# A change to a kernel

A Trainium2 kernel in Tile for eight cores. Each change is traced through the code before it is run; then its result is given, and at the end why.

## The inputs

From the reference program:

~~~python
kernel_name = 'mk_xattn_seq_d1_seqx_r2_9a43aa'
~~~

The reference program's inputs, by name, type and shape, before any split over the cores:

~~~text
x: bfloat16 [8, 512, 1024]
ctx_2048: bfloat16 [8, 512, 1024]
mask_Bx1xSxS2_ff0: bfloat16 [8, 1, 512, 512]
L0_xattn_Wq: bfloat16 [1024, 1024]
L0_xattn_bq: bfloat16 [1024]
L0_xattn_Wk: bfloat16 [1024, 256]
L0_xattn_bk: bfloat16 [256]
L0_xattn_Wv: bfloat16 [1024, 256]
L0_xattn_bv: bfloat16 [256]
L0_xattn_Wo: bfloat16 [1024, 1024]
L0_xattn_bo: bfloat16 [1024]
L0_xattn_gamma: bfloat16 [1024]
L0_xattn_beta: bfloat16 [1024]
~~~

## The kernel

This version passes the check below. Parts that the changes do not touch are left out, as marked.

~~~python
import concourse.bass as bass
import concourse.tile as tile
from concourse import mybir
from concourse.libnrt import (
    PhysicalAddress,
    get_dma_mask_from_physical,
    logical_to_physical_core_id,
)
from concourse.masks import make_identity
from contextlib import ExitStack
F32 = mybir.dt.float32
I32 = mybir.dt.int32
BF16 = mybir.dt.bfloat16
ACT = mybir.ActivationFunctionType
ALU = mybir.AluOpType
AX = mybir.AxisListType
ENG = mybir.EngineType
CORES = ("core_a", "core_b", "hbm")
def input_shard_spec():
    return {
        "x": (CORES, None, None),
        "ctx_2048": (CORES, None, None),
        "mask_Bx1xSxS2_ff0": (CORES, None, None, None),
    }
def kernel(tc, ins, outs):
# ... lines 26 to 35 left out
    SCALE = 1.0 / (32.0 ** 0.5)
    EPS = 1e-6
    outer, es = ExitStack(), ExitStack()
    P1 = outer.enter_context(tc.sbuf_pool(name="persist", bufs=1))
    with es:
        WK = es.enter_context(tc.sbuf_pool(name="work", bufs=2))
        PT = es.enter_context(tc.sbuf_pool(name="ptp", bufs=10))
        PS_S = es.enter_context(tc.psum_pool(name="ps_s", bufs=3))
        PS_M = es.enter_context(tc.psum_pool(name="ps_m", bufs=2))
        xT = P1.tile([128, 8, 512], BF16, name="xT")
        cT = P1.tile([128, 8, 512], BF16, name="cT")
        wq = P1.tile([128, 8, 1024], BF16, name="wq")
        wk = P1.tile([128, 8, 256], BF16, name="wk")
        wv = P1.tile([128, 8, 256], BF16, name="wv")
        wo = P1.tile([128, 8, 1024], BF16, name="wo")
        qT = P1.tile([128, 8, 512], BF16, name="qT")
        kT = P1.tile([128, 2, 512], BF16, name="kT")
        v1 = P1.tile([128, 4, 8, 33], BF16, name="v1")
        em = P1.tile([128, 4, 512], BF16, name="em")
        xr = P1.tile([128, 4, 1024], BF16, name="xr")
        brow = P1.tile([10, 128], BF16, name="brow")
        bqk = P1.tile([128, 10], F32, name="bqk")
        bqt, bkt = bqk[:, 0:8], bqk[:, 8:10]
        bvb = P1.tile([128, 256], BF16, name="bvb")
        bob = P1.tile([128, 1024], BF16, name="bob")
        gab = P1.tile([128, 1024], BF16, name="gab")
        beb = P1.tile([128, 1024], BF16, name="beb")
        ident = P1.tile([128, 128], BF16, name="ident")
        recip = P1.tile([128, 4, 32], F32, name="recip")
        nhalf = P1.tile([128, 1], F32, name="nhalf")
        arena = P1.tile([128, 28, 1024], BF16, name="arena")
        wqr = arena[:, 0:8, :]
        mk = arena[:, 8:10, :].rearrange("p a n -> p (a n)").rearrange("p (c l) -> p c l", c=4)
        cnt = P1.tile([128, 3], F32, name="cnt")
        csum = P1.tile([128, 1], F32, name="csum")
        good1 = P1.tile([128, 128], F32, name="good1")
        good = P1.tile([128, 129], BF16, name="good")
        mine = P1.tile([128, 1], F32, name="mine")
        every = P1.tile([16, 8, 1], F32, name="every")
        ones = P1.tile([128, 128], BF16, name="ones")
        bads = P1.tile([16, 4, 1], F32, name="bads")
        badi = P1.tile([16, 1], I32, name="badi")
        zm = arena[:, 10:12, :].rearrange("p a n -> p (a n)").rearrange("p (c l) -> p c l", c=4)
        ident_s = P1.tile([128, 128], BF16, name="ident_s")
        mk3 = P1.tile([128, 4, 128], BF16, name="mk3")
        zero = P1.tile([128, 512], BF16, name="zero")
# ... lines 82 to 85 left out
        def wview(W, c0, c1, b0=0, b1=8):
            return W[b0 * 128:b1 * 128, c0:c1].rearrange("(b p) n -> p b n", p=128)
# ... lines 88 to 116 left out
        def misc(dt=F32, n=512):
            if bank[0] == "s":
                return PS_S.tile([128, 2 * n], dt, name="spt", tag="sp")[:, 0:n]
            return PS_M.tile([128, n], dt, name="misc", tag="misc")
        bps = []
        def bias_t():
            bps.append(misc(BF16, 1024))
            nc.tensor.transpose(bps[0][:, 0:10], brow[:], ident[0:10, 0:10])
        def bias_c():
            nc.vector.tensor_copy(out=bqk[:], in_=bps[0][:, 0:10])
        def mask_exp(l0, l1):
            nc.scalar.activation(em[:, :, l0:l1], mk[:, :, l0:l1], ACT.Exp)
        def perm_q(a, b0, b1, engs):
            B = slice(b0, b1)
            src = wqr[:, B, a * 512:(a + 1) * 512].rearrange("p b (g j d) -> p b g j d", g=4, j=4)
            dst = wq[:, B, a * 512:(a + 1) * 512].rearrange("p b (j g d) -> p b g j d", g=4, j=4)
            for j in range(4):
                if engs[j] == "act":
                    nc.scalar.copy(dst[:, :, :, j, :], src[:, :, :, j, :])
                else:
                    eng = nc.vector if engs[j] == "dve" else nc.gpsimd
                    eng.tensor_copy(out=dst[:, :, :, j, :], in_=src[:, :, :, j, :])
        def evict_bias(dst, src, b, eng):
            if eng == "act":
                nc.scalar.activation(dst, src, ACT.Identity, bias=b, scale=1.0)
            else:
                nc.vector.tensor_scalar(out=dst, in0=src, scalar1=b, scalar2=None, op0=ALU.add)
        kps = {}
        def proj_k(a, c0, c1):
            kps[a, c0] = ps = misc()
            for b in range(8):
                nc.tensor.matmul(ps[:, 0:c1 - c0], wk[:, b, a * 128:(a + 1) * 128], cT[:, b, c0:c1],
                                 start=b == 0, stop=b == 7)
        def evict_k(a, c0, c1):
            nc.vector.tensor_scalar(out=kT[:, a, c0:c1], in0=kps[a, c0][:, 0:c1 - c0],
                                    scalar1=bkt[:, a:a + 1], scalar2=None, op0=ALU.add)
        qps = {}
        def proj_q(lc, a, j):
            L = slice(lc * 128, (lc + 1) * 128)
            if j == (0 if lc or a else -4):
                qps[lc, a] = misc()
            bs = range(8)
            if not lc and not a:
                bs, j = (range(6), j + 4) if j < 0 else (range(6, 8), j)
            for b in bs:
                nc.tensor.matmul(qps[lc, a][:, j * 128:(j + 1) * 128],
                                 wq[:, b, a * 512 + j * 128:a * 512 + (j + 1) * 128], xT[:, b, L],
                                 start=b == 0 and (j == 0 or bs == range(8)),
                                 stop=b == 7 and (j == 3 or bs == range(8)))
        def evict_q(lc, a):
            L = slice(lc * 128, (lc + 1) * 128)
            nc.vector.tensor_tensor(out=qT[:, a * 4:a * 4 + 4, L],
                                    in0=qps[lc, a][:].rearrange("p (j l) -> p j l", j=4),
                                    in1=bqt[:, a * 4:a * 4 + 4].unsqueeze(2).to_broadcast([128, 4, 128]),
                                    op=ALU.add)
        vps = {}
        def proj_v(c):
            vps[c] = ps = misc()
            for b in range(8):
                nc.tensor.matmul(ps[:, 0:256], cT[:, b, c * 128:(c + 1) * 128], wv[:, b, :], start=b == 0, stop=b == 7)
        def evict_v(c):
            nc.vector.tensor_tensor(out=v1[:, c, :, 0:32], in0=vps[c][:, 0:256].rearrange("p (g d) -> p g d", d=32),
                                    in1=bvb[:].rearrange("p (g d) -> p g d", d=32), op=ALU.add)
        pts = {}
        sps = {}
        def burst(k, gp=None):
            lc, a, c = bursts[k]
            L = slice(lc * 128, (lc + 1) * 128)
            gps_ = range(2) if gp is None else [gp]
            if 0 in gps_:
                pts[lc, a, c] = PT.tile([128, 4, 512], BF16, name="pt", tag="pt")
            for h in gps_:
                sps[k, h] = PS_S.tile([128, 1024], F32, name="sp", tag="sp")
# ... lines 190 to 196 left out
        def expo(k, g):
            nc.scalar.activation(pts[bursts[k]][:, 2 * g:2 * g + 2, :].rearrange("p g n -> p (g n)"), sps[k, g][:],
                                 ACT.Exp, scale=SCALE)
        def mult(k, eng, g0=0, g1=4):
            lc, a, c = bursts[k]
            L = slice(lc * 128, (lc + 1) * 128)
            v = pts[lc, a, c][:, g0:g1, :].rearrange("p g (j l) -> p (g j) l", j=4)
            e = em[:, c, L].unsqueeze(1).to_broadcast([128, 4 * (g1 - g0), 128])
            eng.tensor_tensor(out=v, in0=v, in1=e, op=ALU.mult)
        os_, pvs = {}, {}
        def pv(lc, a, gp, half):
            if half == 0:
                pvs[lc, a, gp] = misc()
            ps = pvs[lc, a, gp]
            g = gp * 2 + half
            for j in range(4):
                hh = half * 4 + j
                for c in range(4):
                    nc.tensor.matmul(ps[:, hh * 33:hh * 33 + 33],
                                     pts[lc, a, c][:, g, j * 128:(j + 1) * 128], v1[:, c, a * 4 + g, :],
                                     start=c == 0, stop=c == 3)
        def pv_last(gp, c0, c1):
            if c0 == 0:
                pvs[3, 1, gp] = misc()
            for hh in range(8):
                g, j = gp * 2 + hh // 4, hh % 4
                for c in range(c0, c1):
                    nc.tensor.matmul(pvs[3, 1, gp][:, hh * 33:hh * 33 + 33],
                                     pts[3, 1, c][:, g, j * 128:(j + 1) * 128], v1[:, c, 4 + g, :],
                                     start=c == 0 and hh == 0, stop=c == 3 and hh == 7)
        def otr_last(gp):
            tps[3, 1, gp] = tp = misc(BF16, 1024)
            for b in range(2):
                nc.tensor.transpose(tp[:, b * 128:(b + 1) * 128],
                                    os_[3][:, 512 + (gp * 2 + b) * 128:512 + (gp * 2 + b + 1) * 128], ident[:])
        def evict_t_last(gp):
            if 3 not in oTs:
                oTs[3] = WK.tile([128, 8, 128], BF16, name="oT", tag="oT")
            nc.scalar.copy(oTs[3][:, 4 + gp * 2:6 + gp * 2, :].rearrange("p b l -> p (b l)"),
                           tps[3, 1, gp][:, 0:256])
        def resid_pe(lc, n):
            ops[lc, n] = misc()
            nc.tensor.matmul(ops[lc, n][:], ident[:], xr[:, lc, n * 512:(n + 1) * 512], start=True, stop=False)
        def stat_pe(lc, n):
            if lc not in sts:
                sts[lc] = WK.tile([128, 2, 6], F32, name="st", tag="st")
            nc.vector.bn_stats(out=sts[lc][:, n, :], in_=ops[lc, n][:])
        nbs = {}
        def nbias(lc):
            nbs[lc] = WK.tile([128, 1], F32, name="nb", tag="nb")
            nc.vector.tensor_scalar(out=nbs[lc][:], in0=mvs[lc][:, 0:1], scalar1=rss[lc][:], scalar2=-1.0,
                                    op0=ALU.mult, op1=ALU.mult)
        def norm_act(lc, n):
            if n == 0:
                yos[lc] = WK.tile([128, 1024], BF16, name="yo", tag="yo", bufs=4)
            nc.scalar.activation(yos[lc][:, n * 512:(n + 1) * 512], ops[lc, n][:], ACT.Identity, bias=nbs[lc][:],
                                 scale=rss[lc][:])
        def center_last(n):
            N = slice(n * 512, (n + 1) * 512)
            if n == 0:
                yos[3] = WK.tile([128, 1024], BF16, name="yo", tag="yo", bufs=4)
                ys[3] = WK.tile([128, 1024], BF16, name="y", tag="y")
            nc.vector.scalar_tensor_tensor(out=ys[3][:, N], in0=ops[3, n][:], scalar=mvs[3][:, 0:1], in1=gab[:, N],
                                           op0=ALU.subtract, op1=ALU.mult)
        def affine_last(n):
            N = slice(n * 512, (n + 1) * 512)
            nc.vector.scalar_tensor_tensor(out=yos[3][:, N], in0=ys[3][:, N], scalar=rss[3][:], in1=beb[:, N],
                                           op0=ALU.mult, op1=ALU.add)
        def filler():
            nc.tensor.matmul(misc()[:], zero[:, 0:128], zero[:], start=True, stop=True)
        def evict_o(lc, a, gp):
            if lc not in os_:
                os_[lc] = WK.tile([128, 1024], BF16, name="o", tag="o")
            h0 = a * 16 + gp * 8
            pvv = pvs[lc, a, gp][:, 0:264].rearrange("p (h e) -> p h e", e=33)
            nc.vector.reciprocal(recip[:, lc, h0:h0 + 8], pvv[:, :, 32])
            nc.vector.tensor_tensor(out=os_[lc][:, h0 * 32:(h0 + 8) * 32].rearrange("p (h d) -> p h d", d=32),
                                    in0=pvv[:, :, 0:32],
                                    in1=recip[:, lc, h0:h0 + 8].unsqueeze(2).to_broadcast([128, 8, 32]),
                                    op=ALU.mult)
        oTs, ys, sts, tps = {}, {}, {}, {}
        def otr(lc, a):
            tps[lc, a] = tp = misc(BF16, 1024)
            for b in range(4):
                nc.tensor.transpose(tp[:, b * 128:(b + 1) * 128],
                                    os_[lc][:, a * 512 + b * 128:a * 512 + (b + 1) * 128], ident[:])
        def evict_t(lc, a):
            if lc not in oTs:
                oTs[lc] = WK.tile([128, 8, 128], BF16, name="oT", tag="oT")
            nc.vector.tensor_copy(out=oTs[lc][:, a * 4:a * 4 + 4, :].rearrange("p b l -> p (b l)"),
                                  in_=tps[lc, a][:, 0:512])
        ops = {}
        def oproj(lc, n, b0):
            N = slice(n * 512, (n + 1) * 512)
            if b0 == 0 and lc < 2:
                ops[lc, n] = misc()
            for b in range(b0, b0 + 2):
                nc.tensor.matmul(ops[lc, n][:], oTs[lc][:, b, :], wo[:, b, N], start=b == 0 and lc < 2, stop=b == 7)
        def resid(lc, n):
            N = slice(n * 512, (n + 1) * 512)
            if lc not in ys:
                ys[lc] = WK.tile([128, 1024], BF16, name="y", tag="y")
                sts[lc] = WK.tile([128, 2, 6], F32, name="st", tag="st")
            nc.vector.tensor_tensor(out=ys[lc][:, N], in0=ops[lc, n][:], in1=xr[:, lc, N], op=ALU.add)
        def stat(lc, n):
            nc.vector.bn_stats(out=sts[lc][:, n, :], in_=ys[lc][:, n * 512:(n + 1) * 512])
        mvs, ves, rss, yos = {}, {}, {}, {}
        def aggr(lc):
            mvs[lc] = WK.tile([128, 2], F32, name="mv", tag="mv")
            ves[lc] = WK.tile([128, 1], F32, name="ve", tag="ve")
            nc.vector.bn_aggr(out=mvs[lc][:], in_=sts[lc][:].rearrange("p a b -> p (a b)"))
            nc.vector.tensor_scalar(out=ves[lc][:], in0=mvs[lc][:, 1:2], scalar1=EPS, scalar2=None, op0=ALU.add)
        def rstd(lc):
            rss[lc] = WK.tile([128, 1], F32, name="rs", tag="rs")
            nc.gpsimd.tensor_tensor(out=rss[lc][:], in0=ves[lc][:], in1=nhalf[:], op=ALU.pow)
        def norm(lc):
            yos[lc] = WK.tile([128, 1024], BF16, name="yo", tag="yo", bufs=4)
            nc.vector.tensor_scalar(out=yos[lc][:], in0=ys[lc][:], scalar1=mvs[lc][:, 0:1], scalar2=rss[lc][:],
                                    op0=ALU.subtract, op1=ALU.mult)
        def scale_g(lc, eng):
            eng.tensor_tensor(out=yos[lc][:], in0=yos[lc][:], in1=gab[:], op=ALU.mult)
        def shift_b(lc, eng):
            eng.tensor_tensor(out=yos[lc][:], in0=yos[lc][:], in1=beb[:], op=ALU.add)
        def guard_m(i):
            op0, lim = [(ALU.is_gt, -200.0), (ALU.is_lt, -80.0), (ALU.is_gt, 16.0)][i]
            nc.vector.tensor_scalar(out=zm, in0=mk, scalar1=lim, scalar2=0.0, op0=op0, op1=ALU.add,
                                    accum_out=cnt[:, i:i + 1])
        def guard_mc():
            nc.vector.tensor_reduce(out=csum[:], in_=cnt[:], op=ALU.add, axis=AX.X)
            nc.vector.tensor_scalar(out=good[:, 128:129], in0=csum[:], scalar1=2048.0, scalar2=None, op0=ALU.is_equal)
        def guard_r(h0, h1):
            r = recip[:].rearrange("p c h -> p (c h)")[:, h0:h1]
            nc.vector.tensor_scalar(out=good1[:, h0:h1], in0=r, scalar1=2.0 ** -60, scalar2=None, op0=ALU.is_ge)
            nc.vector.scalar_tensor_tensor(out=good[:, h0:h1], in0=r, scalar=2.0 ** 60, in1=good1[:, h0:h1],
                                           op0=ALU.is_le, op1=ALU.mult)
        gps = []
        def guard_mm():
            gps.append(misc())
            nc.tensor.matmul(gps[0][:, 0:129], ones[:], good[:], start=True, stop=True)
        def guard_sum():
            nc.vector.tensor_reduce(out=mine[:], in_=gps[0][:, 0:129], op=ALU.add, axis=AX.X)
        def guard_send():
            cc = coll["cc"]
            cc.remote_dma_broadcast_einops(every[:], mine[0:16, :], remote_sem=cc.sems[8], repeat="R p f -> S p R f")
        def guard_all():
            coll["cc"].wait_inc(coll["cc"].sems[8], 16, acquire=[every[:]])
            for n in (4, 2, 1):
                src = every if n == 4 else bads
                nc.gpsimd.tensor_tensor(out=bads[:, 0:n, :], in0=src[:, 0:n, :], in1=src[:, n:2 * n, :], op=ALU.add)
            nc.gpsimd.tensor_scalar(out=badi[:], in0=bads[:, 0, :], scalar1=-1.0, scalar2=8.0 * 128 * 129, op0=ALU.mult,
                                    op1=ALU.add)
        def sent():
            cc = coll["cc"]
            for arm in tc.SwitchCoreId([ENG.Pool], n=256):
                rank = arm.logical % 8
                if rank != 0:
                    root = logical_to_physical_core_id(arm.logical - rank, arm.node_id_4, trn_type="TRN2")
                    cc.wait_inc(cc.sems[9], 8 * bin(get_dma_mask_from_physical(arm.pa.phys, root)).count("1"),
                                block_collective=True, acquire_for_writing=[yos[c][:] for c in range(4)])
        coll = {}
        def send(lc, half=None):
            yo = yos[lc]
            cc = coll["cc"]
            R = slice(lc * 128, (lc + 1) * 128)
            if lc < 2:
                parts = [(lc, 0, 1024)]
            elif lc == 2:
                parts = [(2, 0, 512), (3, 512, 1024)]
            else:
                parts = [(4 + i, i * 256, i * 256 + 256) for i in range(4)]
            now = parts if half is None else parts[2 * half:2 * half + 2]
            for arm in tc.SwitchCoreId([ENG.Pool, ENG.SP], n=256):
                rank = arm.logical % 8
                root = logical_to_physical_core_id(arm.logical - rank, arm.node_id_4, trn_type="TRN2")
                if rank != 0:
                    pa = PhysicalAddress.from_phys(root, node_id=arm.node_id_4)
                    slot = (rank - 1) * 4 + lc
                    mask_bits = get_dma_mask_from_physical(arm.pa.phys, root)
                    for s, c0, c1 in now:
                        cc.remote_dma(
                            arena[:, slot, c0:c1], yo[:, c0:c1], remote_sem=cc.sems[s], pid=pa.pnc,
                            routing_id=pa.rid, dma_engine_mask=mask_bits, local_sem=cc.sems[9])
                else:
                    inc = 0
                    for r in range(1, 8):
                        src = logical_to_physical_core_id(arm.logical + r, arm.node_id_4, trn_type="TRN2")
                        inc += bin(get_dma_mask_from_physical(src, root)).count("1")
                    if lc == 0:
                        cc.wait_entry_barrier(synchronizes=[arena[:]])
                    c0, c1 = now[0][1], now[-1][2]
                    nc.sync.dma_start(out=out[0, R, c0:c1], in_=yo[:, c0:c1])
                    for s, c0, c1 in parts if half != 0 else []:
                        av = arena[:].rearrange("p (r c) n -> p r c n", c=4)[:, :, lc, c0:c1]
                        cc.wait_inc(cc.sems[s], inc, acquire=[av])
                        nc.sync.dma_start(out=out[1:8, R, c0:c1].rearrange("r p f -> p r f"), in_=av)
        units = [(0, 0), (1, 0), (0, 1), (1, 1), (2, 0), (2, 1), (3, 0), (3, 1)]
        bursts = [(lc, a, c) for lc, a in units for c in range(4)]
        pos = {u: i for i, u in enumerate(units)}
        LAST = 31
        todo = {}
        POOLX = {1, 2, 12, 13, 16, 18, 21, 24, 25}
        POOLN = {0}
        PEM = {31}
        PRIO = {
}
        def op(key, eng, dur, deps, prio, f, *args, take=None, give=None):
            todo[key] = dict(key=key, eng=eng, dur=dur, deps=deps, prio=prio + PRIO.get(key, 0.0), f=f, args=args, take=take, give=give)
        def scores(k):
            return [("s", k, 0), ("s", k, 1)] if k in PEM else [("s", k)]
        def masked(k):
            return [("e", k, 0), ("e", k, 1)] if k in PEM else [("x", k)]
        arrive = {"cT0": 3.5, "wk": 4.9, "br": 4.5, "wq0": 7.4, "x0": 8.3, "wq1": 9.1, "cT1": 10.0, "mk0": 10.45,
                  "cT2": 12.25, "x1": 13.35, "wv": 15.0, "bvb": 15.2, "mk1": 15.7, "wqB": 18.8, "x2": 20.6, "mk2": 21.8,
                  "xr": 25.0, "bo": 25.8, "wo": 32.2, "gam": 33.0, "be": 33.8, "mk3": 34.3}
        for a in range(2):
            for p, (c0, c1) in enumerate([(0, 128), (128, 256), (256, 512)]):
                dep = ["bt"] if p or a else []
                op(("k", a, p), "pe", 0.45 if p < 2 else 0.95, ["cT%d" % p, "wk"] + dep, -30 + p, proj_k, a, c0, c1,
                   take="m")
                op(("ke", a, p), "dve", 0.26 if p < 2 else 0.39, [("k", a, p), "bc"], 0, evict_k, a, c0, c1, give=1)
        op("bt", "pe", 0.06, ["br"], -31, bias_t, take="m")
        op("bc", "dve", 0.07, ["bt"], -1, bias_c, give=1)
        for c in range(4):
            op(("v", c), "pe", 1.05, ["wv", ("s", 0), "cT%d" % min(c, 2)], -20, proj_v, c, take="m")
            op(("ve", c), "dve", 0.34, [("v", c), "bvb"], 0.5, evict_v, c, give=1)
        op(("p", 0, 0), "dve", 1.2, ["wq0"], 0.2, perm_q, 0, 0, 6, ["dve"] * 4)
        op(("p", 0, 1), "dve", 0.45, ["wq1"], 0.2, perm_q, 0, 6, 8, ["dve"] * 4)
        op(("p", 1, 0), "dve", 0.81, ["wqB"], 0.6, perm_q, 1, 0, 4, ["dve"] * 4)
        op(("p", 1, 1), "dve", 0.81, ["wqB"], 0.6, perm_q, 1, 4, 8, ["dve"] * 4)
        for i, (l0, l1) in enumerate([(0, 128), (128, 256), (256, 512)]):
            op(("mc", i), "act", 1.0 if i == 2 else 0.6, ["mk%d" % i], 1.5 + 4 * i, mask_exp, l0, l1)
        for u, (lc, a) in enumerate(units):
            for j in range(0 if u else -4, 4):
                first = j == (0 if u else -4)
                op(("q", lc, a, j), "pe", 0.53 if u else 0.4 if j < 0 else 0.13,
                   ["x%d" % min(lc, 2), ("p", a, 0)] + ([("p", a, 1)] if j >= 0 else []) +
                   ([] if first else [("q", lc, a, j - 1)]),
                   4 * u - 2 if u else -25, proj_q, lc, a, j, take="m" if first else None)
            op(("qe", lc, a), "dve", 0.6, [("q", lc, a, 3), "bc"], 0, evict_q, lc, a, give=1)
            last = u == 7
            for c in range(4):
                k = 4 * u + c
                prev = scores(k - 1)[-1:] if k else []
                dep = [("qe", lc, a), ("ke", a, min(c, 2))]
                if k in PEM:
                    for g in range(2):
                        op(("s", k, g), "pe", 0.95, dep + ["mk3"] + (scores(k)[:1] if g else prev), 0, burst, k, g,
                           take="s")
                else:
                    op(("s", k), "pe", 0.47, dep + prev, 0, burst, k, take="s")
                for g in range(2):
                    op(("e", k, g), "act", 0.902,
                       [scores(k)[g if k in PEM else 0]] + ([("e", k, g - 1)] if g else []) +
                       ([("w", k - 10)] if k >= 10 and g == 0 else []), k, expo, k, g, give="s")
                if k == 31:
                    for gp in range(2):
                        if k not in PEM:
                            op(("x", k, gp), "dve", 0.6, [("e", k, gp), ("mc", 2)], -0.4, mult, k, nc.vector,
                               2 * gp, 2 * gp + 2)
                        op(("pv", lc, a, gp, 0), "pe", 0.6, masked(28) + masked(29) + masked(30), 31 + gp / 2.0,
                           pv_last, gp, 0, 3, take="m")
                        op(("pv", lc, a, gp, 1), "pe", 0.19,
                           [("e" if k in PEM else "x", k, gp), ("pv", lc, a, gp, 0)], -3, pv_last, gp, 3, 4)
                        op(("oe", lc, a, gp), "dve", 0.58, [("pv", lc, a, gp, 1)], -2, evict_o, lc, a, gp, give=1)
                        op(("t", lc, a, gp), "pe", 0.13, [("oe", lc, a, gp)], -3, otr_last, gp, take="m")
                        op(("te", lc, a, gp), "act", 0.27, [("t", lc, a, gp)], -3, evict_t_last, gp, give=1)
                    continue
                if k not in PEM:
                    xe, xd, xv = ("pool", 4.0, nc.gpsimd) if k in POOLX else ("dve", 1.13, nc.vector)
                    op(("x", k), xe, xd, [("e", k, 1), ("mc", min(lc, 2))], 1 + k / 1000.0, mult, k, xv)
            for gp in range(0 if last else 2):
                for h in range(2):
                    op(("pv", lc, a, gp, h), "pe", 0.41,
                       [d for c in range(4) for d in masked(4 * u + c)] + [("ve", c) for c in range(4)] +
                       ([("pv", lc, a, gp, 0)] if h else []), 4 * u + 5 + gp / 2.0,
                       pv, lc, a, gp, h, take=None if h else "m")
                op(("oe", lc, a, gp), "dve", 0.58, [("pv", lc, a, gp, 1)], 0, evict_o, lc, a, gp, give=1)
            if last:
                continue
            op(("t", lc, a), "pe", 0.31, [("oe", lc, a, 0), ("oe", lc, a, 1)], 4 * u + 6, otr, lc, a, take="m")
            op(("te", lc, a), "dve", 0.33, [("t", lc, a)], -0.5, evict_t, lc, a, give=1)
        for lc in range(4):
            ub = pos[lc, 1]
            op(("xa", lc), "pool", 2.07, ["xr", "bo"], 3 + lc, lambda lc: nc.gpsimd.tensor_tensor(
                out=xr[:, lc, :], in0=xr[:, lc, :], in1=bob[:], op=ALU.add), lc)
        for lc in range(2):
            ub = pos[lc, 1]
            for n in range(2):
                for b in range(0, 8, 2):
                    op(("o", lc, n, b), "pe", 0.53,
                       [("te", lc, 0), ("te", lc, 1)] +
                       ([("o", lc, n, b - 2)] if b else [("o", lc, 0, 6)] if n else []),
                       4 * ub + 8 + n / 10.0, oproj, lc, n, b, take=None if b else "m")
                op(("y", lc, n), "dve", 0.6, [("o", lc, n, 6), ("xa", lc)], -0.2, resid, lc, n, give=1)
                op(("st", lc, n), "dve", 0.6, [("y", lc, n)], 0.9, stat, lc, n)
            op(("ag", lc), "dve", 0.28, [("st", lc, 0), ("st", lc, 1)], 0.9, aggr, lc)
            op(("rs", lc), "pool", 0.51, [("ag", lc)], 0, rstd, lc)
            op(("nm", lc), "dve", 0.45, [("rs", lc)], 0.9, norm, lc)
        for n in range(2):
            op(("r", 2, n), "pe", 0.27, [("xa", 2), ("te", 2, 0)] + ([("o", 2, 0, 6)] if n else []), 30.6 + n / 10.0,
               resid_pe, 2, n, take="m")
            for b in range(0, 8, 2):
                op(("o", 2, n, b), "pe", 0.53, [("te", 2, 0), ("te", 2, 1), ("o", 2, n, b - 2) if b else ("r", 2, n)],
                   30.6 + n / 10.0, oproj, 2, n, b)
            op(("st", 2, n), "dve", 0.6, [("o", 2, n, 6)], 0.9, stat_pe, 2, n)
            op(("nm", 2, n), "act", 0.665, [("nb", 2), ("o", 2, n, 6)] + ([("nm", 2, 0)] if n else []), 40 + n,
               norm_act, 2, n, give=1)
        op(("ag", 2), "dve", 0.28, [("st", 2, 0), ("st", 2, 1)], 0.9, aggr, 2)
        op(("rs", 2), "pool", 0.51, [("ag", 2)], 0, rstd, 2)
        op(("nb", 2), "dve", 0.13, [("rs", 2)], 0.5, nbias, 2)
        for lc in range(3):
            nm = [("nm", lc)] if lc < 2 else [("nm", 2, 0), ("nm", 2, 1)]
            e, ev, ed = ("pool", nc.gpsimd, 2.07) if lc in POOLN else ("dve", nc.vector, 0.6)
            op(("ga", lc), e, ed, nm + ["gam"], 0.9, scale_g, lc, ev)
            op(("be", lc), e, ed, [("ga", lc), "be"], 0.9, shift_b, lc, ev)
            op(("sd", lc), "pool", 0.3, [("be", lc)], 0, send, lc)
        for n in range(2):
            op(("r", 3, n), "pe", 0.27, [("xa", 3), ("te", 3, 0)], 32, resid_pe, 3, n, take="m")
            for b in range(0, 8, 2):
                dep = [("o", 3, n, b - 2)] if b else [("r", 3, n)]
                op(("o", 3, n, b), "pe", 0.53, dep + [("te", 3, 0) if b < 4 else ("te", 3, 1, b // 2 - 2)],
                   32 if b < 4 else -2, oproj, 3, n, b)
            op(("st", 3, n), "dve", 0.6, [("o", 3, n, 6)], -1, stat_pe, 3, n)
        op(("ag", 3), "dve", 0.28, [("st", 3, 0), ("st", 3, 1)], 0, aggr, 3)
        op(("rs", 3), "pool", 0.51, [("ag", 3)], 0, rstd, 3)
        for n in range(2):
            op(("nm", 3, n), "dve", 0.66, [("ag", 3), "gam"] + ([("af", 3, 0)] if n else []), 0.5 + n, center_last, n)
            op(("af", 3, n), "dve", 0.66, [("nm", 3, n), ("rs", 3), "be"], n, affine_last, n)
            op(("sd", 3, n), "pool", 0.3, [("af", 3, n)] + ([("sd", 3, 0)] if n else []), 0, send, 3, n)
        for i in range(3):
            op(("g", i), "dve", 1.14, ["mk2", ("x", 9)], 1.3, guard_m, i)
        op("g4", "dve", 0.27, [("g", i) for i in range(3)], 1.3, guard_mc)
        op("gr", "dve", 0.41, [("oe", lc, a, gp) for lc in range(3) for a in range(2) for gp in range(2)], 1.03,
           guard_r, 0, 96)
        op("gl", "dve", 0.31, [("oe", 3, a, gp) for a in range(2) for gp in range(2)], -0.5, guard_r, 96, 128)
        op("gm", "pe", 0.15, ["gl", "gr", "g4"], -3, guard_mm, take="m")
        op("gs", "dve", 0.25, ["gm"], -0.5, guard_sum, give=1)
        op("gb", "pool", 0.3, [("sd", 2), "gs"], 0, guard_send)
        op("ga", "pool", 0.3, ["gb", ("sd", 3, 1)], 0, guard_all)
        op("ds", "pool", 0.3, ["ga"], 0, sent)
        end = dict(arrive)
        LAT = {"pe": 0.2, "act": 0.15, "dve": 0.15, "pool": 0.15}
        COLS = {"k": 1024, "v": 2048, "q": 1024, "s": 512, "pv": 528, "t": 512, "o": 1024, "r": 512}
# ... lines 540 to 542 left out
        order = []
# ... lines 544 to 546 left out
        def bank_of(key):
            n = {"q": 3, "pv": 4, "o": 3, "r": 3}.get(key[0]) if type(key) is tuple else None
            return (("o",) if key[0] == "r" else (key[0],)) + tuple(key[1:n]) if n else key
        succ, left, cand_of = {}, {}, {e: [] for e in busy}
        for o in todo.values():
            deps = []
            for d in o["deps"]:
                if type(d) is tuple and d[0] == "w":
                    deps += [("pv",) + bursts[d[1]][:2] + (gp, 1) for gp in range(2)]
                else:
                    deps.append(d)
# ... lines 558 to 562 left out
        def release(o):
            at = 0.0
            for d in o["deps"]:
                src = eng_of.get(d)
                lag = LAT.get(src, 0.0) if src != o["eng"] else 0.13 if src == "dve" else 0.0
                at = max(at, end[d] + lag)
            o["at"] = at
            cand_of[o["eng"]].append(o)
# ... lines 571 to 574 left out
        TINY = 1e-6
        while todo:
# ... lines 577 to 581 left out
            for e in ("act", "pool", "dve", "pe"):
# ... lines 583 to 586 left out
                if e == "pe":
                    tailed = scores(LAST)[-1] not in todo or scores(0)[0] in todo
                    s = [o for o in cand if o["take"] == "s"]
                    if s:
# ... lines 591 to 593 left out
                        else:
                            cand = [o for o in cand if o["take"] != "s"]
                    nm = free["m"] + (free["s"] if tailed else 0)
                    cand = [o for o in cand if o["take"] != "m" or
                            (nm >= 1 and (tailed or not open_m or o["key"][0] not in "qor"))]
                if not cand:
                    nxt += [o["at"] for o in cand_of[e] if o["at"] > t + TINY]
                    if e == "pe":
                        while recent and recent[0][0] < t - 3.4:
                            recent.pop(0)
                        few = t < 5 or sum(r[1] for r in recent) < 4300
                        if few and t > 0.8 and ("st", 3, 1) in todo and nm >= 1:
                            order.append(dict(f=filler, args=(), key="f", pool="m" if free["m"] else "s"))
                            busy["pe"] = t + (0.34 if t > 5 else 0.46)
                            recent.append((t, 512))
                            nxt.append(busy["pe"])
                        else:
                            nxt.append(t + 0.06 if t > 0.8 else 0.82)
                    continue
                o = min(cand, key=lambda o: o["prio"])
                key = o["key"]
                del todo[key]
                cand_of[e].remove(o)
                end[key] = busy[e] = t + o["dur"]
                nxt.append(busy[e])
                order.append(o)
                for x in succ.get(key, []):
                    left[x["key"]] -= 1
                    if not left[x["key"]]:
                        release(x)
                        nxt.append(max(x["at"], t + 0.02))
                if e == "pe":
                    recent.append((t, COLS.get(key[0], 128)))
                    if key[0] in "qor" and key[0] != "r" or key[:2] == ("r", 2):
                        (open_m.discard if key[3:] in ((3,), (6,)) and (key[0] == "q") == (key[3] == 3)
                         else open_m.add)(bank_of(key))
                if o["take"] == "s":
                    free["s"] -= 3 - len(o["args"])
                elif o["take"] == "m":
                    o["pool"] = held_in[bank_of(key)] = "m" if free["m"] > 0 else "s"
                    free[o["pool"]] -= 1
                if o["give"]:
                    what = "s" if o["give"] == "s" else [held_in[bank_of(d)] for d in o["deps"] if bank_of(d) in held_in][0]
                    gives.append((end[key] + 0.15, what))
                    nxt.append(end[key] + 0.15)
            t = max(t + 0.005, min(nxt))
            assert t < 400, len(todo)
        with tc.manual_schedule(engines={ENG.PE, ENG.DVE, ENG.Activation, ENG.Pool}):
            for o in order:
                if o["key"] == ("sd", 0):
                    coll["cc"] = es.enter_context(
                        tc.collective(replica_groups=[list(range(8))], shared_outs=[arena[:], every[:]], sems=10))
                bank[0] = o.get("pool", "m")
                o["f"](*o["args"])
    with outer:
        bad = nc.values_load(badi[0:1, 0:1], min_val=-8 * 128 * 129, max_val=8 * 128 * 129)
        with tc.If(bad != 0, preferred_fallthrough_block=False):
            inner = ExitStack()
            with inner:
                W = inner.enter_context(tc.sbuf_pool(name="slow", bufs=2))
                PA = inner.enter_context(tc.psum_pool(name="slow_a", bufs=2))
                PB = inner.enter_context(tc.psum_pool(name="slow_b", bufs=2))
                PC = inner.enter_context(tc.psum_pool(name="slow_c", bufs=2))
                full = [arena[:, 0:8, :], arena[:, 8:16, :], arena[:, 16:24, :], wq[:]]
                yo = xT[:].rearrange("p (c t) n -> p c (t n)", c=4)
                for lc in range(4):
                    L = slice(lc * 128, (lc + 1) * 128)
                    mrow = W.tile([128, 512], BF16, name="mrow", tag="mrow")
                    nc.sync.dma_start(out=mrow[:], in_=mask[0, 0, L, :])
                    ao = W.tile([128, 1024], BF16, name="ao", tag="ao")
                    for h in range(32):
                        a, g, j = h // 16, h // 4 % 4, h % 4
                        r = slice(32 * g, 32 * g + 32)
                        sp = PA.tile([128, 512], F32, name="ssp", tag="ssp")
                        nc.tensor.matmul(sp[:], qT[r, a * 4 + j, L], kT[r, a, :], start=True, stop=True)
                        t = W.tile([128, 512], F32, name="ts", tag="ts")
                        nc.vector.scalar_tensor_tensor(out=t[:], in0=sp[:], scalar=SCALE, in1=mrow[:], op0=ALU.mult,
                                                       op1=ALU.add)
                        mx = W.tile([128, 1], F32, name="mx", tag="mx")
                        nc.vector.tensor_reduce(out=mx[:], in_=t[:], op=ALU.max, axis=AX.X)
                        nc.vector.tensor_scalar(out=t[:], in0=t[:], scalar1=mx[:], scalar2=None, op0=ALU.subtract)
                        p = W.tile([128, 512], BF16, name="p", tag="p")
                        nc.scalar.activation(p[:], t[:], ACT.Exp)
                        tp = PB.tile([128, 512], BF16, name="stp", tag="stp")
                        for c in range(4):
                            nc.tensor.transpose(tp[:, c * 128:(c + 1) * 128], p[:, c * 128:(c + 1) * 128], ident[:])
                        pT = W.tile([128, 512], BF16, name="pT", tag="pT")
                        nc.vector.tensor_copy(out=pT[:], in_=tp[:])
                        pvp = PC.tile([128, 512], F32, name="spv", tag="spv")
                        for c in range(4):
                            nc.tensor.matmul(pvp[:, 0:33], pT[:, c * 128:(c + 1) * 128], v1[:, c, a * 4 + g, :],
                                             start=c == 0, stop=c == 3)
                        rc = W.tile([128, 1], F32, name="rc", tag="rc")
                        nc.vector.reciprocal(rc[:], pvp[:, 32:33])
                        nc.vector.tensor_scalar(out=ao[:, h * 32:(h + 1) * 32], in0=pvp[:, 0:32], scalar1=rc[:],
                                                scalar2=None, op0=ALU.mult)
                    aT = W.tile([128, 8, 128], BF16, name="aT", tag="aT")
                    for hf in range(2):
                        tp = PB.tile([128, 512], BF16, name="stp", tag="stp")
# ... lines 693 to 696 left out
                    y = W.tile([128, 1024], F32, name="sy", tag="sy")
                    st = W.tile([128, 2, 6], F32, name="sst", tag="sst")
                    for n in range(2):
                        N = slice(n * 512, (n + 1) * 512)
                        op_ = PA.tile([128, 512], F32, name="ssp", tag="ssp")
                        for b in range(8):
                            nc.tensor.matmul(op_[:], aT[:, b, :], wo[:, b, N], start=b == 0, stop=b == 7)
                        nc.vector.tensor_tensor(out=y[:, N], in0=op_[:], in1=xr[:, lc, N], op=ALU.add)
                        nc.vector.bn_stats(out=st[:, n, :], in_=y[:, N])
                    mv = W.tile([128, 2], F32, name="smv", tag="smv")
                    rs = W.tile([128, 1], F32, name="srs", tag="srs")
                    nc.vector.bn_aggr(out=mv[:], in_=st[:].rearrange("p a b -> p (a b)"))
                    nc.vector.tensor_scalar(out=rs[:], in0=mv[:, 1:2], scalar1=EPS, scalar2=None, op0=ALU.add)
                    nc.gpsimd.tensor_tensor(out=rs[:], in0=rs[:], in1=nhalf[:], op=ALU.pow)
                    nc.vector.tensor_scalar(out=y[:], in0=y[:], scalar1=mv[:, 0:1], scalar2=rs[:], op0=ALU.subtract,
                                            op1=ALU.mult)
                    nc.vector.tensor_tensor(out=y[:], in0=y[:], in1=gab[:], op=ALU.mult)
                    nc.vector.tensor_tensor(out=yo[:, lc, :], in0=y[:], in1=beb[:], op=ALU.add)
                with tc.collective(replica_groups=[list(range(8))], shared_outs=[arena[:], wq[:]], sems=4) as cc:
                    for lc in range(4):
                        cc.remote_dma_broadcast_einops(full[lc], yo[:, lc, :], remote_sem=cc.sems[lc],
                                                       repeat="R p f -> S p R f")
                    for lc in range(4):
                        cc.wait_inc(cc.sems[lc], 16, acquire=[full[lc]])
                for lc in range(4):
                    nc.sync.dma_start(out=out[:, lc * 128:(lc + 1) * 128, :].rearrange("r p f -> p r f"), in_=full[lc])
~~~

## The check

Each version is built for the chip and then run in the instruction-level simulator with its race detector on. The run must end, and the outputs must be finite and agree with the reference within bounds. A version can fail by a data race, a semaphore race, a deadlock, NaN or inf, wrong values, a read of memory that it has not written, or a refusal by the build. The simulator fills memory that was never written with NaN and refuses most reads of bytes that still belong to an earlier tile. Tile gives a tile its slot at its first write; tiles of one tag take their slots in the order in which the code first writes them, while other ready work may be reordered; a deadlock over slots is found when the kernel is built. The race detector takes semaphore waits and drains, with what follows from them, as order. Queue order serves between TensorE's matmuls and transposes, except in the row-tile case below; on another engine it does not order a compute instruction's write after an earlier compute instruction's read, whatever the distance. It also counts as data races, when nothing orders them, two engines on one PSUM bank and 32-partition quadrant, reads included; two matmuls from different row tiles of one tiling mode into one bank and quadrant; and two Pool instructions in which different Q7 cores both read or both write the same 16 partitions, the cores being counted from each operand's start partition. A wait on an engine's compute instruction covers its earlier compute instructions. Most reads of SBUF or PSUM bytes last written under another tensor's name are refused, padding included.

## Change 1, to the kernel above

~~~diff
--- before.py
+++ after.py
@@ -337,9 +337,9 @@
             nc.vector.tensor_reduce(out=mine[:], in_=gps[0][:, 0:129], op=ALU.add, axis=AX.X)
         def guard_send():
             cc = coll["cc"]
-            cc.remote_dma_broadcast_einops(every[:], mine[0:16, :], remote_sem=cc.sems[8], repeat="R p f -> S p R f")
+            cc.remote_dma_broadcast_einops(every[:], mine[0:16, :], remote_sem=cc.sems[10], repeat="R p f -> S p R f")
         def guard_all():
-            coll["cc"].wait_inc(coll["cc"].sems[8], 16, acquire=[every[:]])
+            coll["cc"].wait_inc(coll["cc"].sems[10], 16, acquire=[every[:]])
             for n in (4, 2, 1):
                 src = every if n == 4 else bads
                 nc.gpsimd.tensor_tensor(out=bads[:, 0:n, :], in0=src[:, 0:n, :], in1=src[:, n:2 * n, :], op=ALU.add)
@@ -351,19 +351,17 @@
                 rank = arm.logical % 8
                 if rank != 0:
                     root = logical_to_physical_core_id(arm.logical - rank, arm.node_id_4, trn_type="TRN2")
-                    cc.wait_inc(cc.sems[9], 8 * bin(get_dma_mask_from_physical(arm.pa.phys, root)).count("1"),
+                    cc.wait_inc(cc.sems[11], 8 * bin(get_dma_mask_from_physical(arm.pa.phys, root)).count("1"),
                                 block_collective=True, acquire_for_writing=[yos[c][:] for c in range(4)])
         coll = {}
         def send(lc, half=None):
             yo = yos[lc]
             cc = coll["cc"]
             R = slice(lc * 128, (lc + 1) * 128)
-            if lc < 2:
-                parts = [(lc, 0, 1024)]
-            elif lc == 2:
-                parts = [(2, 0, 512), (3, 512, 1024)]
+            if lc < 3:
+                parts = [(2 * lc + i, i * 512, i * 512 + 512) for i in range(2)]
             else:
-                parts = [(4 + i, i * 256, i * 256 + 256) for i in range(4)]
+                parts = [(6 + i, i * 256, i * 256 + 256) for i in range(4)]
             now = parts if half is None else parts[2 * half:2 * half + 2]
             for arm in tc.SwitchCoreId([ENG.Pool, ENG.SP], n=256):
                 rank = arm.logical % 8
@@ -375,7 +373,7 @@
                     for s, c0, c1 in now:
                         cc.remote_dma(
                             arena[:, slot, c0:c1], yo[:, c0:c1], remote_sem=cc.sems[s], pid=pa.pnc,
-                            routing_id=pa.rid, dma_engine_mask=mask_bits, local_sem=cc.sems[9])
+                            routing_id=pa.rid, dma_engine_mask=mask_bits, local_sem=cc.sems[11])
                 else:
                     inc = 0
                     for r in range(1, 8):
@@ -394,11 +392,74 @@
         pos = {u: i for i, u in enumerate(units)}
         LAST = 31
         todo = {}
-        POOLX = {1, 2, 12, 13, 16, 18, 21, 24, 25}
+        POOLX = {0, 1, 2, 9, 12, 14, 20, 24, 26, 28}
         POOLN = {0}
-        PEM = {31}
+        PEM = {-1}
         PRIO = {
-}
+            ('o', 0, 0, 2): -32.07, ('q', 0, 0, -4): 102.17, ('q', 0, 0, -3): 109.15, ('q', 0, 0, -2): 66.04,
+            ('q', 0, 0, -1): 103.30, ('q', 0, 0, 0): 90.00, ('q', 0, 0, 1): 88.69, ('q', 0, 0, 2): 81.06,
+            ('q', 0, 0, 3): 71.63, ('q', 1, 0, 0): 71.47, ('q', 1, 0, 1): 58.62, ('q', 1, 0, 2): 105.62, ('q',
+            1, 0, 3): 66.45, ('q', 0, 1, 0): 69.63, ('q', 0, 1, 1): 58.84, ('q', 0, 1, 2): 54.99, ('q', 0, 1,
+            3): 63.90, ('q', 1, 1, 0): 59.77, ('q', 1, 1, 1): 25.29, ('q', 1, 1, 2): 74.05, ('q', 1, 1, 3):
+            42.31, ('q', 2, 0, 0): 73.10, ('q', 2, 0, 1): 103.44, ('q', 2, 0, 2): 72.05, ('q', 2, 0, 3):
+            168.62, ('q', 2, 1, 0): 77.37, ('q', 2, 1, 1): 77.27, ('q', 2, 1, 2): 101.19, ('q', 2, 1, 3):
+            68.98, ('q', 3, 0, 0): 108.96, ('q', 3, 0, 1): 122.09, ('q', 3, 0, 2): 92.14, ('q', 3, 0, 3):
+            115.48, ('q', 3, 1, 0): 106.46, ('q', 3, 1, 1): 120.76, ('q', 3, 1, 2): 119.59, ('q', 3, 1, 3):
+            116.76, ('s', 5): -41.36, ('oe', 1, 1, 0): -28.59, ('oe', 1, 1, 1): -15.60, ('rs', 0): -4.13,
+            ('rs', 1): -5.09, ('rs', 2): 13.10, ('rs', 3): -0.71, ('g', 0): 44.64, ('g', 1): 21.27, ('g', 2):
+            40.19, ('s', 1): -22.10, ('v', 0): -32.44, ('oe', 0, 1, 0): -24.41, ('pv', 1, 0, 0, 1): 32.76,
+            ('xa', 0): -35.10, ('x', 8): 41.62, ('be', 2): -5.18, ('s', 20): -32.74, 'ds': 7.38, ('pv', 1, 1,
+            0, 1): 40.51, ('nm', 0): -8.94, ('nm', 1): -33.84, ('nm', 2, 0): -0.52, ('nm', 2, 1): -5.61,
+            ('nm', 3, 0): 20.32, ('nm', 3, 1): -17.11, ('o', 0, 0, 0): -68.94, ('o', 0, 0, 4): -77.44, ('o',
+            0, 0, 6): -48.52, ('pv', 2, 0, 0, 0): 51.09, ('pv', 2, 0, 0, 1): 34.01, ('pv', 2, 0, 1, 0): 50.98,
+            ('pv', 2, 0, 1, 1): 57.48, ('s', 14): -1.42, ('o', 0, 1, 0): -39.92, ('o', 0, 1, 2): -54.93, ('o',
+            0, 1, 4): -48.41, ('o', 0, 1, 6): -29.48, ('st', 1, 0): 4.72, ('st', 1, 1): 24.65, ('r', 3, 0):
+            15.81, ('s', 11): -35.19, 'bc': -17.75, ('x', 0): 6.12, ('x', 1): 2.70, ('x', 2): 5.18, ('x', 3):
+            21.45, ('x', 4): 13.40, ('x', 5): 45.19, ('x', 6): 10.61, ('x', 7): 30.74, ('x', 9): 13.96, ('x',
+            10): 7.93, ('x', 11): 16.59, ('x', 12): 19.84, ('x', 13): 22.91, ('x', 14): 45.21, ('x', 15):
+            8.11, ('x', 16): 24.58, ('x', 17): 20.46, ('x', 18): 13.37, ('x', 19): 0.81, ('x', 20): -3.25,
+            ('x', 21): -0.46, ('x', 22): 24.84, ('x', 23): 19.01, ('x', 25): 1.07, ('x', 24): 24.31, ('x',
+            26): 14.12, ('x', 27): 14.04, ('x', 28): 31.75, ('x', 29): 14.96, ('x', 30): 11.92, ('o', 1, 0,
+            0): -29.57, ('o', 1, 0, 2): -41.40, ('o', 1, 0, 4): -40.48, ('o', 1, 0, 6): -37.44, ('o', 1, 1,
+            0): -40.02, ('o', 1, 1, 2): -22.49, ('o', 1, 1, 4): -34.80, ('o', 1, 1, 6): -19.41, ('o', 2, 0,
+            0): -38.27, ('o', 2, 0, 2): -20.83, ('o', 2, 0, 4): -33.36, ('o', 2, 0, 6): -37.68, ('o', 2, 1,
+            0): -76.95, ('o', 2, 1, 2): -60.92, ('o', 2, 1, 4): -70.39, ('o', 2, 1, 6): -74.91, ('o', 3, 0,
+            0): 32.90, ('o', 3, 0, 2): 1.48, ('o', 3, 0, 4): -32.91, ('o', 3, 0, 6): -13.51, ('o', 3, 1, 0):
+            -23.01, ('o', 3, 1, 2): -17.92, ('o', 3, 1, 4): -20.85, ('o', 3, 1, 6): 0.48, ('k', 1, 0): 25.87,
+            ('v', 1): -50.64, ('v', 2): -72.38, ('v', 3): -62.86, ('s', 0): -43.54, ('t', 3, 0): 44.50, ('t',
+            3, 1, 0): 53.16, ('t', 3, 1, 1): 47.01, ('pv', 0, 0, 1, 0): -58.06, ('pv', 0, 0, 1, 1): -30.01,
+            ('te', 0, 0): -38.58, ('te', 1, 0): -17.36, ('te', 0, 1): -18.64, ('te', 1, 1): -26.45, ('te', 2,
+            0): -51.08, ('te', 2, 1): -38.77, ('te', 3, 0): -30.97, ('te', 3, 1, 0): -65.50, ('te', 3, 1, 1):
+            -59.47, ('ve', 2): -24.70, ('pv', 3, 0, 1, 0): 38.27, ('st', 0, 0): 3.30, ('st', 0, 1): 11.29,
+            ('xa', 1): -3.14, ('xa', 2): -38.29, ('xa', 3): -30.49, ('ke', 1, 2): 33.04, ('pv', 0, 1, 1, 0):
+            -48.38, ('oe', 0, 0, 0): -58.74, ('oe', 0, 0, 1): -58.24, ('oe', 1, 0, 0): -17.09, ('oe', 1, 0,
+            1): -52.82, ('oe', 0, 1, 1): -44.94, ('oe', 2, 0, 0): -30.22, ('oe', 2, 0, 1): 4.31, ('oe', 2, 1,
+            0): -21.41, ('oe', 2, 1, 1): -32.72, ('oe', 3, 0, 0): -39.82, ('oe', 3, 0, 1): -61.04, ('oe', 3,
+            1, 0): -25.79, ('oe', 3, 1, 1): -39.11, ('pv', 3, 0, 0, 0): 46.62, ('pv', 3, 0, 0, 1): 63.57,
+            ('pv', 3, 0, 1, 1): 22.03, ('pv', 3, 1, 0, 0): 53.45, ('pv', 3, 1, 0, 1): 76.36, ('pv', 3, 1, 1,
+            0): 48.09, ('pv', 3, 1, 1, 1): 51.54, ('s', 3): -40.28, ('s', 31, 0): -23.95, ('s', 31, 1):
+            -13.56, 'bt': -31.98, ('s', 22): -38.37, ('ke', 0, 1): 51.18, 'gb': 5.89, ('qe', 0, 0): -52.88,
+            ('qe', 1, 0): -14.21, ('qe', 0, 1): -48.21, ('qe', 1, 1): -50.42, ('qe', 2, 0): -38.19, ('qe', 2,
+            1): -35.57, ('qe', 3, 0): -65.35, ('qe', 3, 1): -41.97, ('s', 30): -32.40, ('y', 1, 0): -32.63,
+            ('y', 1, 1): -30.36, ('s', 2): -19.46, ('s', 4): -39.32, ('s', 6): -48.16, ('s', 7): -67.65, ('s',
+            8): -44.94, ('s', 9): -40.28, ('s', 10): -27.72, ('s', 12): -32.16, ('s', 13): -33.13, ('s', 15):
+            3.23, ('s', 16): -60.97, ('s', 17): -37.44, ('s', 18): -19.93, ('s', 19): -12.11, ('s', 21):
+            -32.26, ('s', 23): -10.97, ('s', 24): -26.86, ('s', 25): -30.41, ('s', 26): -26.13, ('s', 27):
+            -33.27, ('s', 28): -31.85, ('s', 29): -20.64, 'gm': 4.82, ('pv', 0, 0, 0, 0): -14.68, ('pv', 0, 0,
+            0, 1): -1.90, ('pv', 1, 0, 0, 0): 62.23, ('pv', 1, 0, 1, 0): 22.92, ('pv', 1, 0, 1, 1): 16.07,
+            ('pv', 0, 1, 0, 0): -12.21, ('pv', 0, 1, 0, 1): -15.98, ('pv', 0, 1, 1, 1): -33.03, ('pv', 1, 1,
+            0, 0): 32.69, ('pv', 1, 1, 1, 0): 33.24, ('pv', 1, 1, 1, 1): 48.78, ('pv', 2, 1, 0, 0): 69.33,
+            ('pv', 2, 1, 0, 1): 83.31, ('pv', 2, 1, 1, 0): 49.20, ('pv', 2, 1, 1, 1): 76.45, ('k', 0, 2):
+            47.54, ('p', 0, 1): -19.68, ('r', 2, 0): 20.72, ('r', 2, 1): 26.57, ('st', 3, 0): 52.01, ('ve',
+            1): -22.24, ('be', 0): -8.77, ('p', 0, 0): 23.43, ('nb', 2): 11.98, ('y', 0, 0): -1.59, ('y', 0,
+            1): 0.54, ('t', 0, 0): 0.92, ('t', 1, 0): 37.46, ('t', 0, 1): 12.55, ('t', 1, 1): 30.01, ('t', 2,
+            0): 17.63, ('t', 2, 1): 38.02, 'g4': 3.38, ('af', 3, 1): 38.50, ('k', 1, 1): 34.07, ('r', 3, 1):
+            -2.70, ('ve', 0): -19.03, ('ve', 3): -25.80, ('ga', 0): -4.20, ('p', 1, 0): 0.84, ('p', 1, 1):
+            6.98, ('ke', 1, 0): 16.63, ('st', 2, 0): 21.50, ('st', 2, 1): 39.72, ('st', 3, 1): 42.13, ('k', 0,
+            0): 19.59, ('k', 0, 1): 33.89, ('k', 1, 2): 47.76, ('ke', 0, 0): 45.08, ('ke', 1, 1): 17.91,
+            ('ke', 0, 2): 36.22, ('mc', 1): 6.56, 'gr': 28.58, ('be', 1): -20.30, ('ag', 2): -0.57, 'gl':
+            -3.52, ('ag', 3): 0.34, ('mc', 0): -17.79, ('mc', 2): 7.39, ('ga', 1): -13.54, 'ga': -6.82, ('ag',
+            1): -7.26, ('ga', 2): -18.57, ('af', 3, 0): 8.42, 'gs': -19.34, ('ag', 0): -21.25}
         def op(key, eng, dur, deps, prio, f, *args, take=None, give=None):
             todo[key] = dict(key=key, eng=eng, dur=dur, deps=deps, prio=prio + PRIO.get(key, 0.0), f=f, args=args, take=take, give=give)
         def scores(k):
@@ -642,7 +703,7 @@
             for o in order:
                 if o["key"] == ("sd", 0):
                     coll["cc"] = es.enter_context(
-                        tc.collective(replica_groups=[list(range(8))], shared_outs=[arena[:], every[:]], sems=10))
+                        tc.collective(replica_groups=[list(range(8))], shared_outs=[arena[:], every[:]], sems=12))
                 bank[0] = o.get("pool", "m")
                 o["f"](*o["args"])
     with outer:
~~~

### Trace

**Step 1. The hunks.**
- `guard_send`, `guard_all`: the guard broadcast moves from `sems[8]` to `sems[10]`.
- `sent`: the local wait moves from `sems[9]` to `sems[11]`; its amount keeps the factor 8.
- `send`: `parts` for lc 0, 1, 2 becomes two pieces of 512 columns on semaphores `2*lc` and `2*lc+1`; lc 3 uses `6+i`.
- `remote_dma`: `local_sem` becomes `cc.sems[11]`.
- `POOLX` is a new set, `PEM = {-1}`, and `PRIO` gains a table that changes the issue order.
- `tc.collective`: `sems=10` becomes `sems=12`.

**Step 2. Semaphore indices.** lc 0 gives 0, 1; lc 1 gives 2, 3; lc 2 gives 4, 5; lc 3 gives 6, 7, 8, 9. The guard has 10 and the local count 11. The indices are 0 to 11, all distinct, and `sems=12` provides them. The guard's send and wait both name `cc.sems[10]`, with amount 16 as before. No index collides.

**Step 3. The root's side of send.** Does each arrival wait match what comes in? For lc 0 a non-root core loops `for s, c0, c1 in now` over (0, 0, 512) and (1, 512, 1024), once each into `arena[:, slot, c0:c1]`. The root loops over the same `parts` and waits `cc.wait_inc(cc.sems[s], inc, acquire=[av])`, where `inc` sums the mask bits of seven peers. Each semaphore carries exactly one DMA per peer, so all seven are needed.

A middle trip, lc 2: `now` is `parts`, `now[0][1]` is 0 and `now[-1][2]` is 1024, so the root's own store covers the row. For lc 3, half 0 is pieces 0 and 1 (columns 0 to 512), half 1 is pieces 2 and 3. With `half != 0` the root waits on all four. `for s, c0, c1 in parts if half != 0 else []` closes this side.

**Step 4. The sender's side.** Does `sent` wait for every local increment? Each `remote_dma` has `local_sem=cc.sems[11]` and `dma_engine_mask=mask_bits`. Let m be `bin(mask).count("1")` for a given core. Before the change, calls per core were: lc 0 one, lc 1 one, lc 2 two, lc 3 four. The sum is 8, and the factor `8 * ...count("1")` agreed with it.

After the change: lc 0 two, lc 1 two, lc 2 two, lc 3 half 0 two, half 1 two. The sum is 10, so 10m increments arrive on `sems[11]`. The wait is still

`cc.wait_inc(cc.sems[11], 8 * bin(...).count("1"), block_collective=True, acquire_for_writing=[yos[c][:] for c in range(4)])`.

So it passes at 8m of 10m. Does anything else consume the missing 2m? The only other uses of `sems[11]` are the increments in `send`. No second wait exists.

**Step 5. Which increments meet that wait?** The ten DMAs of a core are issued by Pool or its queues in the order of `sd` operations, but the Trainium skill's DMA page states that DMAs through the same engine are not ordered in their completion and that an intermediate value of a shared semaphore does not tell which bytes have landed. With one target equal to the total, every increment is needed and this does not matter. With 8m of 10m, different subsets of the ten can meet the wait: two pieces of lc 3 may be outstanding, or pieces of lc 2.

Could an earlier wait order some of them? `guard_all` on Pool waits on `sems[10]`, which counts the broadcasts of `every`, not these DMAs. The root's waits on `sems[0..9]` are on another core. The sender itself waits for none of its own DMAs except in `sent`. Thus the choice of increments is really open on all seven non-root cores, and the claim `acquire_for_writing` on all four `yo` tiles is not covered by the wait. The last 2m increments may also come after the collective has ended and its semaphores are handed on.

**Step 6. Would bytes be overwritten?** The `yo` tiles live in `WK`, which is closed by `with es`. The next writers are in the `slow` pools, under `tc.If(bad != 0)`, which ordinary inputs are not expected to take. So finite wrong output is not the natural effect. The semaphore accounting itself is the visible fault.

**Step 7. PEM = {-1}.** Is anything left undefined for burst 31? `scores(31)` becomes `[("s", 31)]`, `masked(31)` is not used by `pv_last`. The branch `if k not in PEM` adds `("x", 31, gp)` as `mult(k, nc.vector, 2*gp, 2*gp+2)`, and the final PV depends on it through `"e" if k in PEM else "x"`. `free["s"] -= 3 - len(o["args"])` takes 2 for one argument, matching two `sp` tiles. `burst` is partly left out, so its use of PEM is not seen. The unused `PRIO` keys such as `('s', 31, 0)` are never looked up.

**Step 8. POOLX.** `mult` on Pool reads and writes `pts` and `em`, both in SBUF, so the rule that GpSimd cannot touch PSUM is kept. Burst 28 on Pool is finished before PV through `masked(28)`.

**Step 9. PRIO and slots.** Can a reorder block the work tags with two slots? `os_[2]` needs the slot of `os_[0]`, whose last reader is `otr(0, 1)`. Burst 18 has `("w", 8)`, so its exponent follows all PV of unit (0, 1). PV of unit (2, 0) needs burst 18. The transposes of (0, 1) carry priority 8+6+12.55 = 26.55, below 21+51.09 = 72.09 of the next PV, so they go first when both are ready. The `oT` slot of lc 0 is freed by `oproj` at priorities below zero. The order of `("sd", 0)` before `("sd", 1)` rests on simulated times that cannot be computed fully here, since scheduler lines are left out; nothing printed shows a violation.

**Step 10. Weighing.** The arrival semaphores, PEM and POOLX hold. The certain fault, on every schedule, is step 4: ten DMAs post to `sems[11]` while `sent` still asks for eight. The forecast is a semaphore race, since different increments can satisfy the wait. A less likely form is a data-race report on the `yo` tiles, or a builder check on the unmatched count.

Verdict before the run: it fails with a semaphore race (chance of passing: 5 in 100).

### Result

The version was refused by the build.

~~~text
ValueError: the descriptor rings are reset (REBASE) at I-8304 in basic block tile_context_88_test_kernel_if_I-5027_true while send I-4043 (kernel.py:453) may still read them: it counts on its own local_sem, and GpSimd has not waited for that count on every path. Bacc also resets ahead of the first send in or after a branch or loop that sends. Wait on GpSimd ahead of the reset (wait_inc(..., block_collective=True), or nc.gpsimd.wait_ge in a critical section), outside any branch or loop that the send is not in, and hold that order with tc.add_manual_dep. If a hand-written loop waits at its top, wait once more behind it. A wait in a tc.For_i counts if constant bounds give the loop a trip. dma_reset does not wait for sends
~~~

## Trying a fix

Step 4 found this fault: ten sends a core count on `sems[11]`, while `sent` waits with `block_collective=True` for eight times the mask bits. The message names the same gap from the builder's side: send I-4043 "counts on its own local_sem, and GpSimd has not waited for that count on every path" before the ring reset at I-8304.

~~~diff
--- before.py
+++ after.py
@@ -352,5 +352,5 @@
                 if rank != 0:
                     root = logical_to_physical_core_id(arm.logical - rank, arm.node_id_4, trn_type="TRN2")
-                    cc.wait_inc(cc.sems[11], 8 * bin(get_dma_mask_from_physical(arm.pa.phys, root)).count("1"),
+                    cc.wait_inc(cc.sems[11], 10 * bin(get_dma_mask_from_physical(arm.pa.phys, root)).count("1"),
                                 block_collective=True, acquire_for_writing=[yos[c][:] for c in range(4)])
         coll = {}
~~~

With the factor 10 the Pool wait in `sent` equals the two sends of each of lc 0, 1 and 2 and the four of lc 3, so every local count is waited for before the reset in the `bad != 0` branch. The arrival semaphores already match. The remaining risk is the new issue order from `PRIO`, `POOLX` and `PEM`, which the build's refusal kept from being simulated; it could hide a race. Chance of passing: 85 in 100.

The patched version passed the check.

The run confirms that the factor 10 satisfies the build and that the new `PRIO`, `POOLX` and `PEM` pass the check with it; the patched version was not run on a chip. The patch cures the fault: the Pool wait now equals the total of the sends. It gives up no part of the change, and the wait still stands after the last send that counts on `sems[11]`. No run tested the semaphore renumbering or the new order alone.

## Why change 1 failed

The rule that decides the case comes from the message: GpSimd must have waited for the local counts of earlier sends before the descriptor rings are reset, and Bacc also resets ahead of the first send in or after a branch or loop that sends. The sends that follow here are the `cc.remote_dma_broadcast_einops(full[lc], ...)` calls under `tc.If(bad != 0, ...)`, so the reset is likely the one for this slow path. Before the change, the factor 8 equalled the 1+1+2+4 sends of a core, so the Pool wait in `sent` covered them all.

On a chip. The build refuses this version, so no program exists and nothing reaches a chip.

The trace in hindsight. Steps 4 and 5 found the real lines and the right numbers, 8m waited for out of 10m. The error lies in what followed from them. Step 6 went to `tc.If(bad != 0)`, looked only for writers of the `yo` tiles, and concluded "The semaphore accounting itself is the visible fault". It did not ask what the `block_collective=True` wait in `sent` protects. The printed slow path sends again through a second `tc.collective`, and this wait is the only Pool wait on `sems[11]` between the two groups of sends. That makes descriptor reuse, refused while building, the first thing met.

Step 10 then ranked a semaphore race first, assuming that the program would be built, and left "a builder check on the unmatched count" as a less likely form.

Step 5 also treats the `wait_inc` in `guard_all` as a Pool wait. It executes nothing by itself; the Pool add that reads `every` waits for the count.

To carry over. When a change splits or adds sends that share one `local_sem`, recount the sends per core against the factor in the Pool wait. If more sends follow in or after a `tc.If` or loop that sends, as in the `tc.If` here, expect the build to refuse a short wait because the descriptor rings are reset there.
